# A change to a kernel

A Trainium2 kernel in Tile for eight cores. Each change is traced through the code before it is run; then its result is given, and at the end why.

## The inputs

From the reference program:

~~~python
kernel_name = 'mk_macaron_d1_jaxref_r8_138754'
~~~

The reference program's inputs, by name, type and shape, before any split over the cores:

~~~text
L0_attn_x: bfloat16 [2, 1024, 128]
L0_attn_Wq: bfloat16 [128, 128]
L0_attn_bq: bfloat16 [128]
L0_attn_Wk: bfloat16 [128, 1024]
L0_attn_bk: bfloat16 [1024]
L0_attn_Wv: bfloat16 [128, 1024]
L0_attn_bv: bfloat16 [1024]
L0_attn_Wo: bfloat16 [1024, 128]
L0_attn_bo: bfloat16 [128]
L0_attn_Wc: bfloat16 [8, 64]
L0_ffn_group_centroids: bfloat16 [8, 128]
L0_ffn_expert_centroids: bfloat16 [32, 128]
L0_ffn_bias: bfloat16 [32]
L0_ffn_wg: bfloat16 [32, 128, 256]
L0_ffn_wu: bfloat16 [32, 128, 256]
L0_ffn_wd: bfloat16 [32, 256, 128]
L0_ffn_sg: bfloat16 [128, 256]
L0_ffn_su: bfloat16 [128, 256]
L0_ffn_sd: bfloat16 [256, 128]
~~~

## The kernel

This version passes the check below.

~~~python
import contextlib
import numpy as np
import concourse.bass as bass
from concourse import mybir
F32 = mybir.dt.float32
BF = mybir.dt.bfloat16
AF = mybir.ActivationFunctionType
OP = mybir.AluOpType
AX = mybir.AxisListType
R8 = ("core_a", "core_b", "hbm")
GROUPS = [list(range(8))]
E, G, H, D = 32, 8, 256, 128
CAP = 320
def input_shard_spec():
    return {
        "L0_attn_x": (None, R8, None),
        "L0_attn_Wq": (None, R8),
        "L0_attn_bq": (R8,),
        "L0_attn_Wk": (None, R8),
        "L0_attn_Wv": (None, R8),
    }
def kernel(tc, ins, outs):
    nc = tc.nc
    st = contextlib.ExitStack()
    with st:
        cst = st.enter_context(tc.sbuf_pool(name="cst", bufs=1))
        sb = st.enter_context(tc.sbuf_pool(name="sb", bufs=1))
        ps = st.enter_context(tc.psum_pool(name="ps", bufs=1))
        dram = st.enter_context(tc.tile_pool(name="dram", bufs=3, space=bass.MemoryType.DRAM))
        def psA(name, shape=(128, 1024), dt=F32):
            return ps.tile(list(shape), dt, name=name, tag="A", bufs=3)
        def psX(name, shape, dt=F32):
            return ps.tile(list(shape), dt, name=name, tag="X", bufs=2)
        x_bf = cst.tile([128, 2, D], BF, name="x_bf")
        nc.sync.dma_start(out=x_bf[:], in_=ins["L0_attn_x"].rearrange("b p d -> p b d"))
        sgu = cst.tile([128, 2, H], BF, name="sgu")
        wg = cst.tile([128, E, H], BF, name="wg")
        wu = cst.tile([128, E, H], BF, name="wu")
        wd = cst.tile([128, E, 2, D], BF, name="wd")
        sd = cst.tile([128, 2, D], BF, name="sd")
        cent_bf = cst.tile([G + E, D], BF, name="cent_bf")
        nc.scalar.dma_start(out=cent_bf[0:G, :], in_=ins["L0_ffn_group_centroids"][:, :])
        nc.scalar.dma_start(out=cent_bf[G:, :], in_=ins["L0_ffn_expert_centroids"][:, :])
        nc.sync.dma_start(out=sgu[:, 0, :], in_=ins["L0_ffn_sg"][:, :])
        nc.sync.dma_start(out=sgu[:, 1, :], in_=ins["L0_ffn_su"][:, :])
        bias_bf = cst.tile([128, E], BF, name="bias_bf")
        nc.scalar.dma_start(out=bias_bf[:], in_=ins["L0_ffn_bias"][:].unsqueeze(0).broadcast_to([128, E]))
        def wload(c0, c1):
            a = nc.sync.dma_start(out=wg[:, c0:c1, :], in_=ins["L0_ffn_wg"][c0:c1].rearrange("e d h -> d e h"))
            b = nc.sync.dma_start(out=wu[:, c0:c1, :], in_=ins["L0_ffn_wu"][c0:c1].rearrange("e d h -> d e h"))
            return [a, b]
        def wdload(c0, c1):
            return [nc.sync.dma_start(
                out=wd[:, c0:c1, :, :], in_=ins["L0_ffn_wd"][c0:c1].rearrange("e (p j) d -> p e j d", j=2))]
        wload(0, 2)
        wload(2, 4)
        nc.sync.dma_start(out=sd[:], in_=ins["L0_ffn_sd"].rearrange("(p j) d -> p j d", j=2))
        tab = np.zeros((8, 8, 128), np.float32)
        for r in range(8):
            tab[r, :r, :] = 1.0
        tabd = nc.inline_tensor(tab)
        rmask = cst.tile([8, 128], F32, name="rmask")
        pid = nc.scalar.partition_id()
        nc.scalar.dma_start(out=rmask[:], in_=tabd[bass.ds(pid, 1), :, :].rearrange("o k m -> (o k) m"))
        idf = cst.tile([128, 128], F32, name="idf")
        nc.gpsimd.memset(idf[:], 0.0)
        nc.gpsimd.affine_select(out=idf[:], in_=idf[:], compare_op=OP.not_equal, fill=1.0, base=0,
                                pattern=[[-1, 128]], channel_multiplier=1)
        cpow = cst.tile([128, 2], F32, name="cpow")
        nc.vector.memset(cpow[:], -0.5)
        ones_bf = cst.tile([128, 128], BF, name="ones_bf")
        nc.vector.memset(ones_bf[:], 1.0)
        ones8 = cst.tile([8, 128], F32, name="ones8")
        nc.vector.memset(ones8[:], 1.0)
        idb = cst.tile([128, 128], BF, name="idb")
        nc.gpsimd.tensor_copy(out=idb[:], in_=idf[:])
        tri = cst.tile([128, 128], BF, name="tri")
        x0 = sb.tile([128, 2, D], F32, name="x0")
        nc.vector.tensor_copy(out=x0[:], in_=x_bf[:])
        def ln_stats(xt, bs, nm):
            n = len(bs)
            s6 = sb.tile([128, n, 6], F32, name="s6" + nm)
            mv = sb.tile([128, n, 2], F32, name="mv" + nm)
            rstd = sb.tile([128, n], F32, name="rstd" + nm)
            ve = sb.tile([128, n], F32, name="ve" + nm)
            for k, b in enumerate(bs):
                nc.vector.bn_stats(out=s6[:, k, :], in_=xt[:, b, :])
            for k, b in enumerate(bs):
                nc.vector.bn_aggr(out=mv[:, k, :], in_=s6[:, k, :])
            nc.vector.tensor_scalar(out=ve[:], in0=mv[:, :, 1], scalar1=1e-5, scalar2=None, op0=OP.add)
            nc.gpsimd.tensor_tensor(out=rstd[:], in0=ve[:], in1=cpow[:, 0:n], op=OP.pow)
            return mv, rstd
        ch = cst.tile([128, G + E], BF, name="ch")
        cl = cst.tile([128, G + E], BF, name="cl")
        def centroids():
            cent = sb.tile([G + E, D], F32, name="cent")
            cn = sb.tile([G + E, D], F32, name="cn")
            css = sb.tile([G + E, 1], F32, name="css")
            crn = sb.tile([G + E, 1], F32, name="crn")
            nc.vector.tensor_copy(out=cent[:], in_=cent_bf[:])
            nc.vector.tensor_tensor(out=cn[:], in0=cent[:], in1=cent[:], op=OP.mult)
            nc.vector.tensor_reduce(out=css[:], in_=cn[:], axis=AX.X, op=OP.add)
            nc.vector.tensor_scalar(out=css[:], in0=css[:], scalar1=1e-24, scalar2=None, op0=OP.max)
            nc.gpsimd.tensor_tensor(out=crn[:], in0=css[:], in1=cpow[0:G + E, 0:1], op=OP.pow)
            nc.vector.tensor_scalar(out=cn[:], in0=cent[:], scalar1=crn[:], scalar2=None, op0=OP.mult)
            pc = psX("pc", [128, G + E])
            nc.tensor.transpose(pc[:], cn[:], idf[0:G + E, 0:G + E])
            nc.scalar.copy(out=ch[:], in_=pc[:])
            nc.vector.tensor_tensor(out=cl[:], in0=pc[:], in1=ch[:], op=OP.subtract)
        class Moe:
            def __init__(self, xt, bs, nm, n_early, prior=None):
                self.xt, self.bs, self.nm, self.n_early, self.prior = xt, bs, nm, n_early, prior
                self.n = len(bs)
                self.W = 128 * self.n
                self.misc = psA if self.n == 2 else psX
                self.acc = {}
                self.nacc = {b: 0 for b in bs}
            def norm(self):
                nm, n, W, xt = self.nm, self.n, self.W, self.xt
                mv, rstd = ln_stats(xt, self.bs, nm)
                xh = sb.tile([128, n, D], F32, name="xh" + nm)
                for k, b in enumerate(self.bs):
                    nc.vector.tensor_scalar(out=xh[:, k, :], in0=xt[:, b, :], scalar1=mv[:, k, 0:1],
                                            scalar2=rstd[:, k:k + 1], op0=OP.subtract, op1=OP.mult)
                pT = self.misc("pT" + nm, [128, n, 128])
                for k in range(n):
                    nc.tensor.transpose(pT[:, k, :], xh[:, k, :], idf[:])
                pTf = pT[:].rearrange("p k t -> p (k t)")
                self.xT = sb.tile([128, W], BF, name="xT" + nm)
                self.xTl = sb.tile([128, W], BF, name="xTl" + nm)
                nc.scalar.copy(out=self.xT[:], in_=pTf)
                nc.vector.tensor_tensor(out=self.xTl[:], in0=pTf, in1=self.xT[:], op=OP.subtract)
                n2 = sb.tile([128, n], F32, name="n2" + nm)
                self.inv = sb.tile([128, n], F32, name="inv" + nm)
                nc.gpsimd.tensor_tensor(out=n2[:], in0=rstd[:], in1=rstd[:], op=OP.mult)
                nc.gpsimd.tensor_tensor(out=n2[:], in0=n2[:], in1=mv[:, :, 1], op=OP.mult)
                nc.gpsimd.tensor_scalar(out=n2[:], in0=n2[:], scalar1=float(D), scalar2=1e-24, op0=OP.mult, op1=OP.max)
                nc.gpsimd.tensor_tensor(out=self.inv[:], in0=n2[:], in1=cpow[:, 0:n], op=OP.pow)
            def route(self):
                nm, n = self.nm, self.n
                psc = self.misc("psc" + nm, [128, n, G + E])
                for k in range(n):
                    xk = self.xT[:, k * 128:(k + 1) * 128]
                    nc.tensor.matmul(psc[:, k, :], lhsT=xk, rhs=ch[:], start=True, stop=False)
                    nc.tensor.matmul(psc[:, k, :], lhsT=xk, rhs=cl[:], start=False, stop=False)
                    nc.tensor.matmul(psc[:, k, :], lhsT=self.xTl[:, k * 128:(k + 1) * 128], rhs=ch[:], start=False, stop=True)
                sc = psc
                t8 = sb.tile([128, n, 8], F32, name="t8" + nm)
                pen = sb.tile([128, n, G], F32, name="pen" + nm)
                bp = sb.tile([128, n, E], F32, name="bp" + nm)
                mk = sb.tile([128, n, E], F32, name="mk" + nm)
                e8 = sb.tile([128, n, 8], F32, name="e8" + nm)
                msk = sb.tile([128, n, E], BF, name="msk" + nm)
                self.msk = msk
                for k in range(n):
                    nc.vector.max(out=t8[:, k, :], in_=sc[:, k, 0:G])
                for k in range(n):
                    nc.vector.tensor_scalar(out=pen[:, k, :], in0=sc[:, k, 0:G], scalar1=t8[:, k, 3:4], scalar2=-1e9,
                                            op0=OP.is_lt, op1=OP.mult)
                for k in range(n):
                    nc.vector.tensor_tensor(
                        out=bp[:, k, :].rearrange("p (g q) -> p g q", q=4),
                        in0=bias_bf[:].rearrange("p (g q) -> p g q", q=4),
                        in1=pen[:, k, :].unsqueeze(2).broadcast_to([128, G, 4]), op=OP.add)
                for k in range(n):
                    nc.vector.scalar_tensor_tensor(out=mk[:, k, :], in0=sc[:, k, G:], scalar=self.inv[:, k:k + 1],
                                                   in1=bp[:, k, :], op0=OP.mult, op1=OP.add)
                for k in range(n):
                    nc.vector.max(out=e8[:, k, :], in_=mk[:, k, :])
                for k in range(n):
                    nc.vector.tensor_scalar(out=msk[:, k, :], in0=mk[:, k, :], scalar1=e8[:, k, 3:4], scalar2=None, op0=OP.is_ge)
                pct = self.misc("pct" + nm, [1, n * E])
                nc.tensor.matmul(pct[:], lhsT=ones_bf[:, 0:1], rhs=msk[:].rearrange("p k e -> p (k e)"), start=True, stop=True)
                cnt = sb.tile([1, n * E], F32, name="cnt" + nm)
                self.cnts = sb.tile([8, n * E], F32, name="cnts" + nm)
                nc.vector.tensor_copy(out=cnt[:], in_=pct[:])
                with tc.collective(replica_groups=GROUPS, shared_outs=[self.cnts[:]], sems=1) as cc:
                    (recv,) = cc.sems
                    inc = cc.remote_dma_broadcast_einops(self.cnts[:], cnt[:], remote_sem=recv, repeat="R p f -> S (R p) f")
                    cc.wait_inc(recv, inc, acquire=[self.cnts[:]])
                nb = sb.tile([128, n], F32, name="nb" + nm)
                nc.vector.tensor_scalar(out=nb[:], in0=e8[:, :, 0], scalar1=-0.5, scalar2=None, op0=OP.mult)
                th = sb.tile([128, n, E], F32, name="th" + nm)
                for k in range(n):
                    nc.scalar.activation(out=th[:, k, :], in_=mk[:, k, :], func=AF.Tanh, scale=0.5, bias=nb[:, k:k + 1])
                fl = lambda t: t[:].rearrange("p k e -> p (k e)")
                om = sb.tile([128, n, E], F32, name="om" + nm)
                ex = sb.tile([128, n, E], F32, name="ex" + nm)
                self.exs = sb.tile([128, n, E], F32, name="exs" + nm)
                den = sb.tile([128, n], F32, name="den" + nm)
                self.rden = sb.tile([128, n], F32, name="rden" + nm)
                nc.vector.tensor_scalar(out=om[:], in0=th[:], scalar1=-1.0, scalar2=1.0, op0=OP.mult, op1=OP.add)
                nc.vector.reciprocal(out=om[:], in_=om[:])
                nc.vector.scalar_tensor_tensor(out=fl(ex), in0=fl(th), scalar=1.0, in1=fl(om), op0=OP.add, op1=OP.mult)
                for k in range(n):
                    nc.vector.scalar_tensor_tensor(out=self.exs[:, k, :], in0=mk[:, k, :], scalar=e8[:, k, 3:4], in1=ex[:, k, :],
                                                   op0=OP.is_ge, op1=OP.mult, accum_out=den[:, k:k + 1])
                nc.vector.reciprocal(out=self.rden[:], in_=den[:])
            def gates(self):
                nm, n, W = self.nm, self.n, self.W
                pos = self.misc("pos" + nm, [128, n, E])
                for k, b in enumerate(self.bs):
                    mms = [(tri[:], self.msk[:, k, :]), (rmask[:], self.cnts[:, k * E:(k + 1) * E])]
                    if b == 1:
                        first = self.cnts[:, 0:E] if n == 2 else self.prior.cnts[:, 0:E]
                        mms.append((ones8[:], first))
                    for q, (l, r) in enumerate(mms):
                        nc.tensor.matmul(pos[:, k, :], lhsT=l, rhs=r, start=(q == 0), stop=(q == len(mms) - 1))
                fl = lambda t: t[:].rearrange("p k e -> p (k e)")
                gk = sb.tile([128, n, E], F32, name="gk" + nm)
                gate = sb.tile([128, n, E], BF, name="gate" + nm)
                nc.vector.scalar_tensor_tensor(out=fl(gk), in0=fl(pos), scalar=float(CAP), in1=fl(self.exs), op0=OP.is_lt, op1=OP.mult)
                nc.vector.tensor_tensor(out=gate[:], in0=gk[:], in1=self.rden[:].unsqueeze(2).broadcast_to([128, n, E]), op=OP.mult)
                pgt = self.misc("pgt" + nm, [E, n, 128], BF)
                for k in range(n):
                    nc.tensor.transpose(pgt[:, k, :], gate[:, k, :], idb[:])
                gT = sb.tile([E, W], BF, name="gT" + nm)
                nc.vector.tensor_copy(out=gT[:], in_=pgt[:].rearrange("e k t -> e (k t)"))
                gd = dram.tile([E, W], BF, name="gd" + nm)
                nc.sync.dma_start(out=gd[:], in_=gT[:])
                self.gb = sb.tile([128, E, W], BF, name="gb" + nm, tag="gb%d" % n)
                step = 8 if n == 2 else 16
                for c in range(0, E, step):
                    nc.sync.dma_start(out=self.gb[:, c:c + step, :],
                                      in_=gd[c:c + step, :].unsqueeze(0).broadcast_to([128, step, W]))
            def up(self, es, c0, c1, name, evac_u=False):
                w = c1 - c0
                m = len(es)
                N = m * 2 * w
                pa = psA("pa")
                pg = pa[:, 0:N].rearrange("p (e j t) -> p e j t", e=m, j=2)
                pu = pa[:, 512:512 + N].rearrange("p (e j t) -> p e j t", e=m, j=2)
                gated = es[0] is not None and es[0] >= self.n_early
                xg = None
                if gated:
                    xg = sb.tile([128, m, w], BF, name="xg", bufs=6)
                    e0 = es[0]
                    nc.gpsimd.tensor_tensor(out=xg[:], in0=self.xT[:, c0:c1].unsqueeze(1).broadcast_to([128, m, w]),
                                            in1=self.gb[:, e0:e0 + m, c0:c1], op=OP.mult)
                for k, e in enumerate(es):
                    wv_ = (sgu[:, 0, :] if e is None else wg[:, e, :]).rearrange("p (q j) -> p j q", j=2)
                    for j in range(2):
                        nc.tensor.matmul(pg[:, k, j, :], lhsT=wv_[:, j, :], rhs=self.xT[:, c0:c1], start=True, stop=True)
                for k, e in enumerate(es):
                    wv_ = (sgu[:, 1, :] if e is None else wu[:, e, :]).rearrange("p (q j) -> p j q", j=2)
                    for j in range(2):
                        nc.tensor.matmul(pu[:, k, j, :], lhsT=wv_[:, j, :], rhs=(xg[:, k, :] if gated else self.xT[:, c0:c1]),
                                         start=True, stop=True)
                s = sb.tile([128, 512], BF, name="s", bufs=4)
                nc.scalar.activation(out=s[:, 0:N], in_=pa[:, 0:N], func=AF.Silu)
                if es[0] is None or gated:
                    h = sb.tile([128, 512], BF, name="h", bufs=5)
                else:
                    h = sb.tile([128, 512], BF, name="hraw", bufs=20)
                if evac_u:
                    u = sb.tile([128, 512], BF, name="u", bufs=4)
                    nc.scalar.copy(out=u[:, 0:N], in_=pa[:, 512:512 + N])
                    nc.vector.tensor_tensor(out=h[:, 0:N], in0=s[:, 0:N], in1=u[:, 0:N], op=OP.mult)
                else:
                    nc.vector.tensor_tensor(out=h[:, 0:N], in0=s[:, 0:N], in1=pa[:, 512:512 + N], op=OP.mult)
                return h[:, 0:N].rearrange("p (e j t) -> p e j t", e=m, j=2), gated or es[0] is None
            def down(self, es, h, gated, c0, c1):
                w = c1 - c0
                m = len(es)
                if not gated:
                    hg = sb.tile([128, m, 2, w], BF, name="hg", bufs=3)
                    for k, e in enumerate(es):
                        nc.vector.tensor_tensor(out=hg[:, k], in0=h[:, k],
                                                in1=self.gb[:, e, c0:c1].unsqueeze(1).broadcast_to([128, 2, w]), op=OP.mult)
                    h = hg
                for k, e in enumerate(es):
                    for j in range(2):
                        wj = sd[:, j, :] if e is None else wd[:, e, j, :]
                        for t in range(w // 128):
                            b = self.bs[c0 // 128 + t]
                            if b not in self.acc:
                                self.acc[b] = psX("acc" + self.nm, [128, 128])
                            n = self.nacc[b]
                            nc.tensor.matmul(self.acc[b][:], lhsT=wj, rhs=h[:, k, j, t * 128:(t + 1) * 128],
                                             start=(n == 0), stop=(n == 2 * (E + 1) - 1))
                            self.nacc[b] += 1
            def finish(self, b, xo):
                accs = sb.tile([128, 128], F32, name="accs", bufs=2)
                nc.scalar.copy(out=accs[:], in_=self.acc[b][:])
                po = psX("po", [128, 128])
                nc.tensor.transpose(po[:], accs[:], idf[:])
                nc.vector.scalar_tensor_tensor(out=xo[:, b, :], in0=po[:], scalar=0.5, in1=self.xt[:, b, :], op0=OP.mult, op1=OP.add)
        x1 = sb.tile([128, 2, D], F32, name="x1")
        A = Moe(x0, [0, 1], "a", n_early=16)
        A.norm()
        centroids()
        nc.gpsimd.affine_select(out=tri[:], in_=ones_bf[:], compare_op=OP.is_gt, fill=0.0, base=0,
                                pattern=[[1, 128]], channel_multiplier=-1)
        A.route()
        wload(4, 8)
        wload(8, 12)
        pend = []
        def flush(M, lag, c0, c1):
            while len(pend) > lag:
                es, hh, gt = pend.pop(0)
                M.down(es, hh, gt, c0, c1)
        hs, gt = A.up([None], 0, 256, "hs")
        A.down([None], hs, gt, 0, 256)
        early = []
        for e in range(16):
            hh, gt = A.up([e], 0, 256, "hr", evac_u=(e % 2 == 1))
            early.append(([e], hh, gt))
            if e == 2:
                wdload(0, 8)
                wload(12, 16)
            if e == 4:
                A.gates()
                wload(16, 20)
                wdload(8, 16)
                wload(20, 24)
                wload(24, 28)
                wdload(16, 24)
                wload(28, 32)
                wdload(24, 32)
        SPLIT = 24
        for e in range(16, SPLIT):
            hh, gt = A.up([e], 0, 256, "hl", evac_u=(e % 2 == 1))
            pend.append(([e], hh, gt))
            for _ in range(2):
                if early:
                    es_, h_, g_ = early.pop(0)
                    A.down(es_, h_, g_, 0, 256)
            flush(A, 2, 0, 256)
        flush(A, 0, 0, 256)
        while early:
            es_, h_, g_ = early.pop(0)
            A.down(es_, h_, g_, 0, 256)
        wk = cst.tile([128, 128], BF, name="wk")
        wv = cst.tile([128, 128], BF, name="wv")
        wq = cst.tile([128, 16], BF, name="wq")
        bq = cst.tile([128, 2], BF, name="bq")
        wo = cst.tile([128, 8, D], BF, name="wo")
        bvT = cst.tile([128, 8], BF, name="bvT")
        bo = cst.tile([1, D], BF, name="bo")
        wcbd = cst.tile([128, 128], BF, name="wcbd")
        kw = cst.tile([128, 128], BF, name="kw")
        wqp = cst.tile([128, 2, 128], BF, name="wqp")
        bqp = cst.tile([128, 2], F32, name="bqp")
        kb = cst.tile([128, 1], F32, name="kb")
        bob = cst.tile([128, D], F32, name="bob")
        vsb = cst.tile([128, 16, 2, 65], BF, name="vsb")
        onef = cst.tile([1, 128], F32, name="onef")
        with nc.allow_non_contiguous_dma(reason="small weights"):
            nc.sync.dma_start(out=wk[:], in_=ins["L0_attn_Wk"][:, :])
            nc.sync.dma_start(out=wv[:], in_=ins["L0_attn_Wv"][:, :])
            nc.sync.dma_start(out=wq[:], in_=ins["L0_attn_Wq"][:, :])
            nc.sync.dma_start(out=wo[:], in_=ins["L0_attn_Wo"].rearrange("(r k) d -> k r d", k=128))
            nc.sync.dma_start(out=bvT[:], in_=ins["L0_attn_bv"].rearrange("(r k) -> k r", k=128))
            nc.sync.dma_start(out=bo[:], in_=ins["L0_attn_bo"][:].unsqueeze(0))
            nc.gpsimd.memset(wcbd[:], 0.0)
            nc.gpsimd.memset(bq[:], 0.0)
            for h in range(2):
                nc.sync.dma_start(out=wcbd[64 * h:64 * h + 64, 32 * h:32 * h + 8], in_=ins["L0_attn_Wc"].rearrange("d l -> l d"))
                nc.sync.dma_start(out=bq[32 * h:32 * h + 8, h:h + 1], in_=ins["L0_attn_bq"][8 * h:8 * h + 8].unsqueeze(1))
        nc.gpsimd.memset(wqp[:], 0.0)
        nc.gpsimd.memset(vsb[:, :, :, 64:65], 1.0)
        nc.gpsimd.memset(kb[:], 0.0)
        nc.gpsimd.memset(onef[:], 1.0)
        for h in range(2):
            nc.gpsimd.tensor_copy(out=wqp[:, h, 32 * h:32 * h + 8], in_=wq[:, 8 * h:8 * h + 8])
        nc.gpsimd.tensor_copy(out=bqp[:], in_=bq[:])
        pw = psA("pw", [128, 128], BF)
        nc.tensor.transpose(pw[:], wk[:], idb[:])
        wkT = sb.tile([128, 128], BF, name="wkT")
        nc.scalar.copy(out=wkT[:], in_=pw[:])
        pk = psA("pk", [128, 128])
        nc.tensor.matmul(pk[:], lhsT=wkT[:], rhs=wcbd[:], start=True, stop=True)
        nc.scalar.copy(out=kw[:], in_=pk[:])
        pb = psA("pb", [1, 128])
        for r in range(8):
            nc.tensor.matmul(pb[:], lhsT=bvT[:, r:r + 1], rhs=wo[:, r, :], start=(r == 0), stop=(r == 7))
        br = sb.tile([1, 128], F32, name="br")
        nc.vector.tensor_tensor(out=br[:], in0=pb[:], in1=bo[:], op=OP.add)
        pbb = psA("pbb", [128, 128])
        nc.tensor.matmul(pbb[:], lhsT=onef[:], rhs=br[:], start=True, stop=True)
        nc.scalar.copy(out=bob[:], in_=pbb[:])
        hT = [cst.tile([128, 128], BF, name=f"hT{b}") for b in range(2)]
        hA = [cst.tile([128, 8, 128], BF, name=f"hA{b}") for b in range(2)]
        x1b = sb.tile([128, 2, D], F32, name="x1b")
        def gather_h(b):
            mv, rstd = ln_stats(x1, [b], f"h{b}")
            xh = sb.tile([128, D], BF, name="xhb", bufs=2)
            nc.vector.tensor_scalar(out=xh[:], in0=x1[:, b, :], scalar1=mv[:, 0, 0:1],
                                    scalar2=rstd[:, 0:1], op0=OP.subtract, op1=OP.mult)
            pT = psX("pTb", [128, 128], BF)
            nc.tensor.transpose(pT[:], xh[:], idb[:])
            nc.vector.tensor_copy(out=hT[b][:], in_=pT[:])
            with tc.collective(replica_groups=GROUPS, shared_outs=[hA[b][:]], sems=1) as cc:
                (recv,) = cc.sems
                inc = cc.remote_dma_broadcast_einops(hA[b][:], hT[b][:], remote_sem=recv, repeat="R p f -> S p R f")
                cc.wait_inc(recv, inc, acquire=[hA[b][:]])
            nc.gpsimd.tensor_tensor(out=x1b[:, b, :], in0=x1[:, b, :], in1=bob[:], op=OP.add)
        for b in range(2):
            for e in range(SPLIT, E, 2):
                hh, gt = A.up([e, e + 1], b * 128, (b + 1) * 128, "hl")
                pend.append(([e, e + 1], hh, gt))
                flush(A, 2, b * 128, (b + 1) * 128)
            flush(A, 0, b * 128, (b + 1) * 128)
            A.finish(b, x1)
            gather_h(b)
        qm = [cst.tile([128, 8, 2, 128], BF, name=f"qm{b}") for b in range(2)]
        kt = [cst.tile([128, 1024], BF, name=f"kt{b}") for b in range(2)]
        yT = [cst.tile([128, 1024], BF, name=f"yT{b}") for b in range(2)]
        yTr = [cst.tile([128, 8, 128], BF, name=f"yTr{b}") for b in range(2)]
        def proj(b):
            hf = hA[b][:].rearrange("p r t -> p (r t)")
            pkk = psA("pkk")
            for c in range(2):
                nc.tensor.matmul(pkk[:, c * 512:(c + 1) * 512], lhsT=kw[:], rhs=hf[:, c * 512:(c + 1) * 512], start=True, stop=True)
            nc.scalar.activation(out=kt[b][:], in_=pkk[:], func=AF.Identity, bias=kb[:])
            for h in range(2):
                pq = psA("pq")
                for c in range(2):
                    nc.tensor.matmul(pq[:, c * 512:(c + 1) * 512], lhsT=wqp[:, h, :], rhs=hf[:, c * 512:(c + 1) * 512], start=True, stop=True)
                nc.vector.tensor_scalar(out=qm[b][:, :, h, :], in0=pq[:].rearrange("p (i t) -> p i t", i=8),
                                        scalar1=bqp[:, h:h + 1], scalar2=None, op0=OP.add)
            pv = psA("pv", [128, 8, 2, 64])
            for jj in range(8):
                nc.tensor.matmul(pv[:, jj, :, :].rearrange("p h l -> p (h l)"), lhsT=hf[:, jj * 128:(jj + 1) * 128],
                                 rhs=wv[:], start=True, stop=True)
            nc.vector.tensor_copy(out=vsb[:, b * 8:b * 8 + 8, :, 0:64], in_=pv[:])
        def attend(b, mid=None):
            blocks = [(i, j) for i in range(8) for j in range(i + 1)]
            where = {}
            todo = list(range(8))
            def finish(i):
                py = psX("py", [128, 2, 65])
                for h in range(2):
                    for j in range(i + 1):
                        pt, q = where[i, j]
                        nc.tensor.matmul(py[:, h, :], lhsT=pt[:, q, h, :], rhs=vsb[:, b * 8 + j, h, :],
                                         start=(j == 0), stop=(j == i))
                rs = sb.tile([128, 2], F32, name="rs", bufs=3)
                nc.vector.reciprocal(out=rs[:], in_=py[:, :, 64])
                ys = sb.tile([128, 2, 64], BF, name="ys", bufs=3)
                nc.vector.tensor_tensor(out=ys[:], in0=py[:, :, 0:64], in1=rs[:].unsqueeze(2).broadcast_to([128, 2, 64]), op=OP.mult)
                pyt = psX("pyt", [128, 128], BF)
                nc.tensor.transpose(pyt[:], ys[:].rearrange("p h l -> p (h l)"), idb[:])
                nc.vector.tensor_copy(out=yT[b][:, i * 128:(i + 1) * 128], in_=pyt[:])
            nch = len(blocks) // 4
            for c in range(nch + 2):
                if c < nch:
                    blk = blocks[c * 4:(c + 1) * 4]
                    pS = psA("pS", [128, 4, 256])
                    pt = sb.tile([128, 4, 2, 128], BF, name="pt", bufs=8)
                    for q, (i, j) in enumerate(blk):
                        where[i, j] = (pt, q)
                        nc.tensor.matmul(pS[:, q, :], lhsT=kt[b][:, j * 128:(j + 1) * 128],
                                         rhs=qm[b][:, i, :, :].rearrange("p h t -> p (h t)"), start=True, stop=True)
                    nc.scalar.activation(out=pt[:].rearrange("p n h t -> p n (h t)"), in_=pS[:], func=AF.Exp, scale=0.125)
                    for q, (i, j) in enumerate(blk):
                        if i == j:
                            nc.gpsimd.affine_select(out=pt[:, q, :, :], in_=pt[:, q, :, :], compare_op=OP.is_ge, fill=0.0,
                                                    base=0, pattern=[[0, 2], [1, 128]], channel_multiplier=-1)
                if mid is not None and c == 4:
                    mid()
                done = (c - 1) * 4
                while todo and (todo[0] + 1) * (todo[0] + 2) // 2 <= done:
                    finish(todo.pop(0))
        def exchange_y(b):
            with tc.collective(replica_groups=GROUPS, shared_outs=[yTr[b][:]], sems=1) as cc:
                (recv,) = cc.sems
                inc = cc.remote_dma_broadcast_einops(yTr[b][:], yT[b][:].rearrange("p (s f) -> p s f", s=8), remote_sem=recv,
                                                     rearrange="R p S f -> S p R f")
                cc.wait_inc(recv, inc, acquire=[yTr[b][:]])
        x2 = sb.tile([128, 2, D], F32, name="x2")
        def out_proj(b):
            pa = psX("pao", [128, 128])
            for r in range(8):
                nc.tensor.matmul(pa[:], lhsT=yTr[b][:, r, :], rhs=wo[:, r, :], start=(r == 0), stop=(r == 7))
            nc.vector.tensor_tensor(out=x2[:, b, :], in0=pa[:], in1=x1b[:, b, :], op=OP.add)
        proj(0)
        attend(0, mid=lambda: proj(1))
        exchange_y(0)
        NE0, NE1 = 16, 0
        C0 = Moe(x2, [0], "c", n_early=NE0)
        C1 = Moe(x2, [1], "d", n_early=NE1, prior=C0)
        out_proj(0)
        C0.norm()
        C0.route()
        C0.gates()
        attend(1)
        exchange_y(1)
        x3 = sb.tile([128, 2, D], F32, name="x3")
        xall = [cst.tile([128, 8, 128], BF, name=f"xall{b}") for b in range(2)]
        def emit_out(b):
            xb = sb.tile([128, 128], BF, name=f"xb{b}")
            nc.vector.tensor_copy(out=xb[:], in_=x3[:, b, :])
            with tc.collective(replica_groups=GROUPS, shared_outs=[xall[b][:]], sems=1) as cc:
                (recv,) = cc.sems
                inc = cc.remote_dma_broadcast_einops(xall[b][:], xb[:], remote_sem=recv, repeat="R p f -> S p R f")
                cc.wait_inc(recv, inc, acquire=[xall[b][:]])
            nc.sync.dma_start(out=outs[0][b].rearrange("(r p) d -> p r d", r=8), in_=xall[b][:])
        def run(M, b, between=None):
            hs, gt = M.up([None], 0, 128, "hs")
            M.down([None], hs, gt, 0, 128)
            early = []
            for e in range(0, M.n_early, 2):
                hh, gt = M.up([e, e + 1], 0, 128, "hr")
                early.append(([e, e + 1], hh, gt))
                if between is not None and e == 4:
                    between()
                    between = None
            for e in range(M.n_early, E, 2):
                hh, gt = M.up([e, e + 1], 0, 128, "hl")
                pend.append(([e, e + 1], hh, gt))
                if early:
                    es_, h_, g_ = early.pop(0)
                    M.down(es_, h_, g_, 0, 128)
                flush(M, 2, 0, 128)
            flush(M, 0, 0, 128)
            while early:
                es_, h_, g_ = early.pop(0)
                M.down(es_, h_, g_, 0, 128)
            M.finish(b, x3)
            emit_out(b)
        def prep1():
            out_proj(1)
            C1.norm()
            C1.route()
            C1.gates()
        run(C0, 0, between=prep1)
        run(C1, 1)
~~~

## The check

Each version is built for the chip and then run in the instruction-level simulator with its race detector on. The run must end, and the outputs must be finite and agree with the reference within bounds. A version can fail by a data race, a semaphore race, a deadlock, NaN or inf, wrong values, a read of memory that it has not written, or a refusal by the build. The simulator fills memory that was never written with NaN and refuses most reads of bytes that still belong to an earlier tile. Tile gives a tile its slot at its first write; tiles of one tag take their slots in the order in which the code first writes them, while other ready work may be reordered; a deadlock over slots is found when the kernel is built.

## Change 1, to the kernel above

~~~diff
--- before.py
+++ after.py
@@ -31,6 +31,10 @@
             return ps.tile(list(shape), dt, name=name, tag="A", bufs=3)
         def psX(name, shape, dt=F32):
             return ps.tile(list(shape), dt, name=name, tag="X", bufs=2)
+        def after(dmas, mm):
+            for d in dmas:
+                tc.add_manual_dep(d.ins, mm.ins.name, mybir.DependencyInfo(
+                    mybir.DependencyClass.Sync, mybir.DependencyReason.DATA), reason="pace the weight loads")
         x_bf = cst.tile([128, 2, D], BF, name="x_bf")
         nc.sync.dma_start(out=x_bf[:], in_=ins["L0_attn_x"].rearrange("b p d -> p b d"))
         sgu = cst.tile([128, 2, H], BF, name="sgu")
@@ -38,6 +42,14 @@
         wu = cst.tile([128, E, H], BF, name="wu")
         wd = cst.tile([128, E, 2, D], BF, name="wd")
         sd = cst.tile([128, 2, D], BF, name="sd")
+        warm = cst.tile([128, 512], BF, name="warm")
+        nc.vector.memset(warm[:], 0.0)
+        dum = cst.tile([128, 1], F32, name="dum")
+        nc.vector.memset(dum[:], 0.0)
+        nc.scalar.activation(out=dum[:], in_=dum[:], func=AF.Silu)
+        pwm = psA("pwm")
+        for _ in range(18):
+            nc.tensor.matmul(pwm[:, 0:512], lhsT=warm[:, 0:128], rhs=warm[:], start=True, stop=True)
         cent_bf = cst.tile([G + E, D], BF, name="cent_bf")
         nc.scalar.dma_start(out=cent_bf[0:G, :], in_=ins["L0_ffn_group_centroids"][:, :])
         nc.scalar.dma_start(out=cent_bf[G:, :], in_=ins["L0_ffn_expert_centroids"][:, :])
@@ -54,6 +66,8 @@
                 out=wd[:, c0:c1, :, :], in_=ins["L0_ffn_wd"][c0:c1].rearrange("e (p j) d -> p e j d", j=2))]
         wload(0, 2)
         wload(2, 4)
+        wload(4, 8)
+        wload(8, 12)
         nc.sync.dma_start(out=sd[:], in_=ins["L0_ffn_sd"].rearrange("(p j) d -> p j d", j=2))
         tab = np.zeros((8, 8, 128), np.float32)
         for r in range(8):
@@ -76,7 +90,6 @@
         nc.gpsimd.tensor_copy(out=idb[:], in_=idf[:])
         tri = cst.tile([128, 128], BF, name="tri")
         x0 = sb.tile([128, 2, D], F32, name="x0")
-        nc.vector.tensor_copy(out=x0[:], in_=x_bf[:])
         def ln_stats(xt, bs, nm):
             n = len(bs)
             s6 = sb.tile([128, n, 6], F32, name="s6" + nm)
@@ -97,13 +110,11 @@
             cn = sb.tile([G + E, D], F32, name="cn")
             css = sb.tile([G + E, 1], F32, name="css")
             crn = sb.tile([G + E, 1], F32, name="crn")
-            nc.vector.tensor_copy(out=cent[:], in_=cent_bf[:])
-            nc.vector.tensor_tensor(out=cn[:], in0=cent[:], in1=cent[:], op=OP.mult)
-            nc.vector.tensor_reduce(out=css[:], in_=cn[:], axis=AX.X, op=OP.add)
-            nc.vector.tensor_scalar(out=css[:], in0=css[:], scalar1=1e-24, scalar2=None, op0=OP.max)
+            nc.scalar.activation(out=cent[:], in_=cent_bf[:], func=AF.Square, accum_out=css[:])
+            nc.gpsimd.tensor_scalar(out=css[:], in0=css[:], scalar1=1e-24, scalar2=None, op0=OP.max)
             nc.gpsimd.tensor_tensor(out=crn[:], in0=css[:], in1=cpow[0:G + E, 0:1], op=OP.pow)
-            nc.vector.tensor_scalar(out=cn[:], in0=cent[:], scalar1=crn[:], scalar2=None, op0=OP.mult)
-            pc = psX("pc", [128, G + E])
+            nc.scalar.activation(out=cn[:], in_=cent_bf[:], func=AF.Copy, scale=crn[:])
+            pc = psA("pc", [128, G + E])
             nc.tensor.transpose(pc[:], cn[:], idf[0:G + E, 0:G + E])
             nc.scalar.copy(out=ch[:], in_=pc[:])
             nc.vector.tensor_tensor(out=cl[:], in0=pc[:], in1=ch[:], op=OP.subtract)
@@ -218,9 +229,9 @@
                 nc.vector.tensor_copy(out=gT[:], in_=pgt[:].rearrange("e k t -> e (k t)"))
                 gd = dram.tile([E, W], BF, name="gd" + nm)
                 nc.sync.dma_start(out=gd[:], in_=gT[:])
-                self.gb = sb.tile([128, E, W], BF, name="gb" + nm, tag="gb%d" % n)
+                self.gb = sb.tile([128, E, W], BF, name="gb" + nm, tag="gb%d" % n, bufs=3 - n)
                 step = 8 if n == 2 else 16
-                for c in range(0, E, step):
+                for c in ([16, 0, 24, 8] if n == 2 else [16, 0]):
                     nc.sync.dma_start(out=self.gb[:, c:c + step, :],
                                       in_=gd[c:c + step, :].unsqueeze(0).broadcast_to([128, step, W]))
             def up(self, es, c0, c1, name, evac_u=False):
@@ -244,7 +255,7 @@
                 for k, e in enumerate(es):
                     wv_ = (sgu[:, 1, :] if e is None else wu[:, e, :]).rearrange("p (q j) -> p j q", j=2)
                     for j in range(2):
-                        nc.tensor.matmul(pu[:, k, j, :], lhsT=wv_[:, j, :], rhs=(xg[:, k, :] if gated else self.xT[:, c0:c1]),
+                        self.last = nc.tensor.matmul(pu[:, k, j, :], lhsT=wv_[:, j, :], rhs=(xg[:, k, :] if gated else self.xT[:, c0:c1]),
                                          start=True, stop=True)
                 s = sb.tile([128, 512], BF, name="s", bufs=4)
                 nc.scalar.activation(out=s[:, 0:N], in_=pa[:, 0:N], func=AF.Silu)
@@ -276,9 +287,10 @@
                             if b not in self.acc:
                                 self.acc[b] = psX("acc" + self.nm, [128, 128])
                             n = self.nacc[b]
-                            nc.tensor.matmul(self.acc[b][:], lhsT=wj, rhs=h[:, k, j, t * 128:(t + 1) * 128],
+                            mm = nc.tensor.matmul(self.acc[b][:], lhsT=wj, rhs=h[:, k, j, t * 128:(t + 1) * 128],
                                              start=(n == 0), stop=(n == 2 * (E + 1) - 1))
                             self.nacc[b] += 1
+                            self.last = mm
             def finish(self, b, xo):
                 accs = sb.tile([128, 128], F32, name="accs", bufs=2)
                 nc.scalar.copy(out=accs[:], in_=self.acc[b][:])
@@ -288,48 +300,34 @@
         x1 = sb.tile([128, 2, D], F32, name="x1")
         A = Moe(x0, [0, 1], "a", n_early=16)
         A.norm()
+        nc.gpsimd.tensor_copy(out=x0[:], in_=x_bf[:])
         centroids()
         nc.gpsimd.affine_select(out=tri[:], in_=ones_bf[:], compare_op=OP.is_gt, fill=0.0, base=0,
                                 pattern=[[1, 128]], channel_multiplier=-1)
         A.route()
-        wload(4, 8)
-        wload(8, 12)
         pend = []
         def flush(M, lag, c0, c1):
             while len(pend) > lag:
                 es, hh, gt = pend.pop(0)
                 M.down(es, hh, gt, c0, c1)
         hs, gt = A.up([None], 0, 256, "hs")
+        after(wload(12, 16), A.last)
         A.down([None], hs, gt, 0, 256)
-        early = []
+        early = [[], []]
         for e in range(16):
             hh, gt = A.up([e], 0, 256, "hr", evac_u=(e % 2 == 1))
-            early.append(([e], hh, gt))
-            if e == 2:
-                wdload(0, 8)
-                wload(12, 16)
-            if e == 4:
+            for b in range(2):
+                early[b].append(([e], hh[:, :, :, b * 128:(b + 1) * 128], gt))
+            if e == 3:
                 A.gates()
-                wload(16, 20)
-                wdload(8, 16)
-                wload(20, 24)
-                wload(24, 28)
-                wdload(16, 24)
-                wload(28, 32)
-                wdload(24, 32)
-        SPLIT = 24
-        for e in range(16, SPLIT):
-            hh, gt = A.up([e], 0, 256, "hl", evac_u=(e % 2 == 1))
-            pend.append(([e], hh, gt))
-            for _ in range(2):
-                if early:
-                    es_, h_, g_ = early.pop(0)
-                    A.down(es_, h_, g_, 0, 256)
-            flush(A, 2, 0, 256)
-        flush(A, 0, 0, 256)
-        while early:
-            es_, h_, g_ = early.pop(0)
-            A.down(es_, h_, g_, 0, 256)
+            if e == 5:
+                after(wload(16, 20), A.last)
+            if e == 9:
+                after(wdload(16, 20) + wdload(0, 4), A.last)
+            if e == 12:
+                after(wload(20, 24), A.last)
+            if e == 14:
+                after(wdload(20, 24) + wdload(4, 8), A.last)
         wk = cst.tile([128, 128], BF, name="wk")
         wv = cst.tile([128, 128], BF, name="wv")
         wq = cst.tile([128, 16], BF, name="wq")
@@ -345,40 +343,44 @@
         bob = cst.tile([128, D], F32, name="bob")
         vsb = cst.tile([128, 16, 2, 65], BF, name="vsb")
         onef = cst.tile([1, 128], F32, name="onef")
-        with nc.allow_non_contiguous_dma(reason="small weights"):
-            nc.sync.dma_start(out=wk[:], in_=ins["L0_attn_Wk"][:, :])
-            nc.sync.dma_start(out=wv[:], in_=ins["L0_attn_Wv"][:, :])
-            nc.sync.dma_start(out=wq[:], in_=ins["L0_attn_Wq"][:, :])
-            nc.sync.dma_start(out=wo[:], in_=ins["L0_attn_Wo"].rearrange("(r k) d -> k r d", k=128))
-            nc.sync.dma_start(out=bvT[:], in_=ins["L0_attn_bv"].rearrange("(r k) -> k r", k=128))
-            nc.sync.dma_start(out=bo[:], in_=ins["L0_attn_bo"][:].unsqueeze(0))
-            nc.gpsimd.memset(wcbd[:], 0.0)
-            nc.gpsimd.memset(bq[:], 0.0)
+        nc.gpsimd.memset(wcbd[:], 0.0)
+        nc.gpsimd.memset(bq[:], 0.0)
+        def attn_loads(mm):
+            def ld(**kw):
+                after([nc.sync.dma_start(**kw)], mm)
+            with nc.allow_non_contiguous_dma(reason="small weights"):
+                ld(out=wk[:], in_=ins["L0_attn_Wk"][:, :])
+                ld(out=wv[:], in_=ins["L0_attn_Wv"][:, :])
+                ld(out=wq[:], in_=ins["L0_attn_Wq"][:, :])
+                ld(out=wo[:], in_=ins["L0_attn_Wo"].rearrange("(r k) d -> k r d", k=128))
+                ld(out=bvT[:], in_=ins["L0_attn_bv"].rearrange("(r k) -> k r", k=128))
+                ld(out=bo[:], in_=ins["L0_attn_bo"][:].unsqueeze(0))
+                for h in range(2):
+                    ld(out=wcbd[64 * h:64 * h + 64, 32 * h:32 * h + 8], in_=ins["L0_attn_Wc"].rearrange("d l -> l d"))
+                    ld(out=bq[32 * h:32 * h + 8, h:h + 1], in_=ins["L0_attn_bq"][8 * h:8 * h + 8].unsqueeze(1))
+        def attn_setup():
+            nc.gpsimd.memset(wqp[:], 0.0)
+            nc.gpsimd.memset(vsb[:, :, :, 64:65], 1.0)
+            nc.gpsimd.memset(kb[:], 0.0)
+            nc.gpsimd.memset(onef[:], 1.0)
             for h in range(2):
-                nc.sync.dma_start(out=wcbd[64 * h:64 * h + 64, 32 * h:32 * h + 8], in_=ins["L0_attn_Wc"].rearrange("d l -> l d"))
-                nc.sync.dma_start(out=bq[32 * h:32 * h + 8, h:h + 1], in_=ins["L0_attn_bq"][8 * h:8 * h + 8].unsqueeze(1))
-        nc.gpsimd.memset(wqp[:], 0.0)
-        nc.gpsimd.memset(vsb[:, :, :, 64:65], 1.0)
-        nc.gpsimd.memset(kb[:], 0.0)
-        nc.gpsimd.memset(onef[:], 1.0)
-        for h in range(2):
-            nc.gpsimd.tensor_copy(out=wqp[:, h, 32 * h:32 * h + 8], in_=wq[:, 8 * h:8 * h + 8])
-        nc.gpsimd.tensor_copy(out=bqp[:], in_=bq[:])
-        pw = psA("pw", [128, 128], BF)
-        nc.tensor.transpose(pw[:], wk[:], idb[:])
-        wkT = sb.tile([128, 128], BF, name="wkT")
-        nc.scalar.copy(out=wkT[:], in_=pw[:])
-        pk = psA("pk", [128, 128])
-        nc.tensor.matmul(pk[:], lhsT=wkT[:], rhs=wcbd[:], start=True, stop=True)
-        nc.scalar.copy(out=kw[:], in_=pk[:])
-        pb = psA("pb", [1, 128])
-        for r in range(8):
-            nc.tensor.matmul(pb[:], lhsT=bvT[:, r:r + 1], rhs=wo[:, r, :], start=(r == 0), stop=(r == 7))
-        br = sb.tile([1, 128], F32, name="br")
-        nc.vector.tensor_tensor(out=br[:], in0=pb[:], in1=bo[:], op=OP.add)
-        pbb = psA("pbb", [128, 128])
-        nc.tensor.matmul(pbb[:], lhsT=onef[:], rhs=br[:], start=True, stop=True)
-        nc.scalar.copy(out=bob[:], in_=pbb[:])
+                nc.gpsimd.tensor_copy(out=wqp[:, h, 32 * h:32 * h + 8], in_=wq[:, 8 * h:8 * h + 8])
+            nc.gpsimd.tensor_copy(out=bqp[:], in_=bq[:])
+            pw = psA("pw", [128, 128], BF)
+            nc.tensor.transpose(pw[:], wk[:], idb[:])
+            wkT = sb.tile([128, 128], BF, name="wkT")
+            nc.scalar.copy(out=wkT[:], in_=pw[:])
+            pk = psA("pk", [128, 128])
+            nc.tensor.matmul(pk[:], lhsT=wkT[:], rhs=wcbd[:], start=True, stop=True)
+            nc.scalar.copy(out=kw[:], in_=pk[:])
+            pb = psA("pb", [1, 128])
+            for r in range(8):
+                nc.tensor.matmul(pb[:], lhsT=bvT[:, r:r + 1], rhs=wo[:, r, :], start=(r == 0), stop=(r == 7))
+            br = sb.tile([1, 128], F32, name="br")
+            nc.vector.tensor_tensor(out=br[:], in0=pb[:], in1=bo[:], op=OP.add)
+            pbb = psA("pbb", [128, 128])
+            nc.tensor.matmul(pbb[:], lhsT=onef[:], rhs=br[:], start=True, stop=True)
+            nc.scalar.copy(out=bob[:], in_=pbb[:])
         hT = [cst.tile([128, 128], BF, name=f"hT{b}") for b in range(2)]
         hA = [cst.tile([128, 8, 128], BF, name=f"hA{b}") for b in range(2)]
         x1b = sb.tile([128, 2, D], F32, name="x1b")
@@ -396,13 +398,31 @@
                 cc.wait_inc(recv, inc, acquire=[hA[b][:]])
             nc.gpsimd.tensor_tensor(out=x1b[:, b, :], in0=x1[:, b, :], in1=bob[:], op=OP.add)
         for b in range(2):
-            for e in range(SPLIT, E, 2):
-                hh, gt = A.up([e, e + 1], b * 128, (b + 1) * 128, "hl")
+            c0, c1 = b * 128, (b + 1) * 128
+            for e in range(16, E, 2):
+                hh, gt = A.up([e, e + 1], c0, c1, "hl", evac_u=(e % 4 == 2))
                 pend.append(([e, e + 1], hh, gt))
-                flush(A, 2, b * 128, (b + 1) * 128)
-            flush(A, 0, b * 128, (b + 1) * 128)
+                if b == 0:
+                    if e == 16:
+                        after(wload(24, 28), A.last)
+                    if e == 18:
+                        after(wdload(24, 28) + wdload(8, 12), A.last)
+                    if e == 20:
+                        after(wload(28, 32), A.last)
+                    if e == 22:
+                        after(wdload(28, 32) + wdload(12, 16), A.last)
+                    if e == 26:
+                        attn_loads(A.last)
+                if e >= 18:
+                    for _ in range(2):
+                        A.down(*early[b].pop(0), c0, c1)
+                flush(A, 2, c0, c1)
+            flush(A, 0, c0, c1)
+            while early[b]:
+                A.down(*early[b].pop(0), c0, c1)
             A.finish(b, x1)
             gather_h(b)
+        attn_setup()
         qm = [cst.tile([128, 8, 2, 128], BF, name=f"qm{b}") for b in range(2)]
         kt = [cst.tile([128, 1024], BF, name=f"kt{b}") for b in range(2)]
         yT = [cst.tile([128, 1024], BF, name=f"yT{b}") for b in range(2)]
~~~

### Trace

1. The diff in order.
 - `after`: manual dependencies from weight DMAs on a matmul.
 - `warm` [128,512] BF, `dum` [128,1], a Silu on `dum`, and 18 matmuls into `pwm` (PSUM tag A).
 - `wload(4, 8)` and `wload(8, 12)` move up.
 - The vector copy `x_bf` to `x0` is removed from the setup.
 - `centroids`: Square with accumulator, max on GpSimd, a scaled Copy; `pc` moves from tag X to tag A.
 - `gb` gets `bufs=3 - n`; its chunk order becomes [16,0,24,8] or [16,0].
 - `self.last` is recorded in `up` and `down`.
 - `nc.gpsimd.tensor_copy(out=x0[:], in_=x_bf[:])` is added after `A.norm()`.
 - `early` becomes two lists of half tiles; the weight loads are spread over the loop; the `SPLIT` loop is removed.
 - The attention loads become `attn_loads`; the setup becomes `attn_setup`, called after the per-batch loop.
 - The per-batch loop runs e from 16 and pops `early[b]`.

2. Warm-up. `pwm` is [128,1024] F32, 4 KiB or two banks; tag A has 3 slots, six banks, and X has 2 slots of one bank. Each matmul writes `pwm[:, 0:512]`, one bank, with start and stop set. Operands are `warm`, zeroed by `nc.vector.memset(warm[:], 0.0)` first. `dum` is memset before its Silu. Nothing reads `pwm`, so its slot is free after the eighteenth matmul. No fault here.

3. Pacing. `after(wload(12, 16), A.last)`: does a DMA wait on something that itself waits on the DMA? `A.last` is the last shared-expert `up` matmul, reading `sgu` and `xT`, neither of which comes from wg[12:16]. The load at e=5 covers experts 16 to 19, first used after the 16-trip loop. In the b=0 loop, e=16 loads wg/wu 24..27, used at e=24; e=20 loads 28..31, used at e=28. Each dependency points back in the program, so these edges alone form no cycle.

4. `wd` loads against `down`. Loads: 16..19 and 0..3 at e=9; 20..23 and 4..7 at e=14; 24..27 and 8..11 at e=18; 28..31 and 12..15 at e=22. Pops: e=18 takes early 0 and 1; e=26 takes 8 and 9; e=30 takes 12 and 13; the tail loop takes 14 and 15. `flush` with lag 2 downs 16,17 at e=20 and 28..31 at the final flush. Every `wd` slice is written in program order before its read.

5. Slots. `hraw` has 20 buffers and 16 live tiles in phase A. The gated `h` tiles have 5 buffers, with three live. Accumulators `acc[0]` and `acc[1]` both take tag X slots in the shared `down`; `finish(0)` copies `acc[0]` out before `po` needs its slot, so `po` can reuse it while `acc[1]` stays. After `po` is read, `pTb` takes that slot. No cycle. Counts: each batch has 2 matmuls for the shared expert, 32 for early and 32 for late, giving 66 = 2·33, so the stop falls on n=65.

6. `centroids`. Square on `cent_bf` writes `cent` and accumulates `css`; GpSimd reads and writes SBUF only, `css`, `cpow` and `crn`. The Copy uses `scale=crn[:]`, a per-partition operand, which the Trainium skill's ScalarE activation page allows. `pc` is F32 in PSUM, read by ScalarE and VectorE. `cn` is written before the transpose. Legal.

7. `x0`. Who writes it before its first read? The diff removes
 `nc.vector.tensor_copy(out=x0[:], in_=x_bf[:])`
 and `A = Moe(x0, [0, 1], "a", n_early=16)` stays. `A.norm()` is called on the next line; it sets `xt = self.xt`, which is `x0`, and calls `ln_stats(xt, self.bs, nm)`. The first statement there that touches it is
 `nc.vector.bn_stats(out=s6[:, k, :], in_=xt[:, b, :])` with b=0, then b=1.
 Then `nc.vector.tensor_scalar(out=xh[:, k, :], in0=xt[:, b, :], ...)` reads it again. The only write of `x0` is `nc.gpsimd.tensor_copy(out=x0[:], in_=x_bf[:])`, after `A.norm()`. Could the scheduler move the copy up? Dependencies follow program order, so the copy is a write after those reads and is held behind them. No hunk changes `norm` or `ln_stats` to read `x_bf`. The read therefore finds `x0` never written, and without even a slot given by a first write.

8. `bob`. `gather_h(b)` ends with `nc.gpsimd.tensor_tensor(out=x1b[:, b, :], in0=x1[:, b, :], in1=bob[:], op=OP.add)`. It is called for b=0 and b=1 inside the loop. `bob` is written only by `nc.scalar.copy(out=bob[:], in_=pbb[:])` within `attn_setup()`, which now stands after that loop. Formerly that copy came before `gather_h`. Both trips read `bob` unwritten: a second fault of the same kind, met later.

9. Remaining moved names. `wcbd` and `bq` are memset before `attn_loads` writes their blocks; `wqp`, `kb`, `vsb`, `onef` are set in `attn_setup` before `proj(0)`; `wq`, `wk`, `wo`, `bvT`, `bo` are loaded at e=26 of b=0, before `attn_setup`. These are in order.

10. `gb`. For n=2, one buffer of 16 KiB; for n=1, two of 8 KiB. Chunks [16,0,24,8] with step 8 cover 0..31; [16,0] with step 16 cover 0..31. Complete. Growth is about 9 KiB plus 1 KiB, small.

11. Weighing. The reads of `x0` in step 7 are the earliest and are certain on every schedule, since the only write stands later in the program. `bob` is certain too, but later. The unwritten bytes would be NaN if the access were let through, yet the illegal read comes before any NaN is seen. The forecast is a failure by a read of memory never written, at `bn_stats` of `x0`.

Verdict before the run: it reads memory that it has not written, or goes out of bounds (chance of passing: 2 in 100).

### Result

The version read memory that it had not written, or went out of bounds.

~~~text
concourse.bass_interp.WorkerFailure: Worker process crashed during simulation: 1 (exit code 1), 2 (exit code 1), 3 (exit code 1), 4 (exit code 1), 5 (exit code 1), 6 (exit code 1), 7 (exit code 1)
Worker 1 raised RuntimeError: Attempt to read data for sbuf tensor x0_171 (id: 23) accessed memory that's uninitialized
(The other workers' errors are in this exception's `raised`, and on stderr.)
~~~

## Trying a fix

Step 7 found this fault: `x0_171` in the message is `x0`, whose only write follows `A.norm()`. The copy belongs before that call. Step 8 found the same slip with `bob`; the `x1b` add must follow `attn_setup()`, whose loads are deliberately late.

~~~diff
--- before.py
+++ after.py
@@ -300,6 +300,6 @@
         x1 = sb.tile([128, 2, D], F32, name="x1")
         A = Moe(x0, [0, 1], "a", n_early=16)
+        nc.gpsimd.tensor_copy(out=x0[:], in_=x_bf[:])
         A.norm()
-        nc.gpsimd.tensor_copy(out=x0[:], in_=x_bf[:])
         centroids()
         nc.gpsimd.affine_select(out=tri[:], in_=ones_bf[:], compare_op=OP.is_gt, fill=0.0, base=0,
@@ -397,5 +397,4 @@
                 inc = cc.remote_dma_broadcast_einops(hA[b][:], hT[b][:], remote_sem=recv, repeat="R p f -> S p R f")
                 cc.wait_inc(recv, inc, acquire=[hA[b][:]])
-            nc.gpsimd.tensor_tensor(out=x1b[:, b, :], in0=x1[:, b, :], in1=bob[:], op=OP.add)
         for b in range(2):
             c0, c1 = b * 128, (b + 1) * 128
@@ -424,4 +423,6 @@
             gather_h(b)
         attn_setup()
+        for b in range(2):
+            nc.gpsimd.tensor_tensor(out=x1b[:, b, :], in0=x1[:, b, :], in1=bob[:], op=OP.add)
         qm = [cst.tile([128, 8, 2, 128], BF, name=f"qm{b}") for b in range(2)]
         kt = [cst.tile([128, 1024], BF, name=f"kt{b}") for b in range(2)]
~~~

`x0` is now written from the loaded `x_bf` before `bn_stats`, and both `x1b` halves are added after `bob` is filled and before `out_proj` reads them. No tile or buffer is added, so space totals stay as they were. The remaining risk is a fault the first read hid, in the pacing edges, the scaled Copy in `centroids` or the exchanges. The counts of 66 matmuls and the slot order hold, so a pass is likely. Chance of passing: 88 in 100.

The patched version passed the check.

The run confirms that the two moves together pass; neither ran alone, so the `bob` mend is not proven necessary by a run, and the patched version was not run on a chip. The patch cures the fault. It gives up the late place of the `x0` copy, which stays on GpSimd but now precedes the statistics, and lets both `x1b` adds wait for `attn_setup()`. Calling `attn_setup()` before the first `gather_h(b)` would also put the write of `bob` before its reads (not run).

## Why change 1 failed

The rule that decides the case is that a tile must be written before the code reads it; Tile takes dependencies from program order, so a later write cannot serve an earlier read. It comes from the code's order and the check's refusal of unwritten memory. Before the change, the vector copy in the setup protected these reads. That the reader is `bn_stats` is likely; the message names only the tensor.

A chip would be harmed: the layer norm would take whatever bytes SBUF held (not run).

The trace in hindsight. Step 7 decided it, and the message confirms its tensor.

Two statements are false. Step 7 says "without even a slot given by a first write"; the program was built and the message names an SBUF tensor with an id, so it had a place and lacked only data. Step 10 says "Growth is about 9 KiB plus 1 KiB"; the second n=1 `gb` adds 32·128·2 bytes = 8 KiB and `warm` adds 1 KiB, about 9 KiB in all.

Step 8's second fault, `bob`, is real in the code, though the failing run stopped earlier. The patched version lacks it: both `x1b` adds stand after `attn_setup()`.

Steps 3, 4 and 5 hold, the 66 matmuls per accumulator among them.

To carry over. When a change moves a write of a tile later, or a setup call that holds one, list every statement and call between the old and new place, follow its arguments and closures into the helpers, and check that none reads the data which that write was to supply.
